# A change to a kernel

A Trainium2 kernel in raw Bass. Each change is traced through the code before it is run; then its result is given, and at the end why.

## The inputs

From the reference program:

~~~python
kernel_name = 'mk_flamingo_gated_d4_seqx_r4_b9c0dd'
~~~

The reference program's inputs, by name, type and shape:

~~~text
x: float32 [4, 1024, 256]
ctx_768: float32 [4, 77, 192]
mask_BxS2_bk0: bool [4, 77]
g_xattn: float32 [4]
g_ffn: float32 [4]
L0_xattn_ln_x_g: float32 [192]
L0_xattn_ln_x_b: float32 [192]
L0_xattn_ln_l_g: float32 [256]
L0_xattn_ln_l_b: float32 [256]
L0_xattn_qn_g: float32 [64]
L0_xattn_kn_g: float32 [64]
L0_xattn_Wq: float32 [256, 256]
L0_xattn_Wkv: float32 [512, 192]
L0_xattn_Wlkv: float32 [512, 256]
L0_xattn_Wo: float32 [256, 256]
L0_xattn_bo: float32 [256]
L0_ffn_router_w: float32 [256, 8]
L0_ffn_router_b: float32 [8]
L0_ffn_expert_w: float32 [8, 256, 256]
L0_ffn_expert_b: float32 [8, 256]
L1_xattn_Wq: float32 [256, 256]
L1_xattn_bq: float32 [256]
L1_xattn_Wk: float32 [192, 256]
L1_xattn_bk: float32 [256]
L1_xattn_Wv: float32 [192, 256]
L1_xattn_bv: float32 [256]
L1_xattn_Wo: float32 [256, 256]
L1_xattn_bo: float32 [256]
L1_ffn_gate_w: float32 [256, 8]
L1_ffn_w1: float32 [8, 256, 128]
L1_ffn_w2: float32 [8, 128, 256]
L1_ffn_w3: float32 [8, 256, 128]
L2_xattn_Wq: float32 [256, 1024]
L2_xattn_Wkv: float32 [192, 2048]
L2_xattn_Wproj: float32 [1024, 256]
L2_xattn_bproj: float32 [256]
L2_ffn_kernel: float32 [256, 256]
L2_ffn_bias: float32 [256]
L2_ffn_a: float32 [256, 16]
L2_ffn_b: float32 [16, 256]
L3_xattn_Wq: float32 [256, 256]
L3_xattn_bq: float32 [256]
L3_xattn_Wk: float32 [192, 256]
L3_xattn_bk: float32 [256]
L3_xattn_Wv: float32 [192, 256]
L3_xattn_bv: float32 [256]
L3_xattn_W1: float32 [256, 512]
L3_xattn_b1: float32 [512]
L3_xattn_W2: float32 [512, 256]
L3_xattn_b2: float32 [256]
L3_ffn_router_w: float32 [8, 256]
L3_ffn_w1: float32 [8, 256, 1024]
L3_ffn_b1: float32 [8, 1024]
L3_ffn_w2: float32 [8, 1024, 256]
L3_ffn_b2: float32 [8, 256]
~~~

## The kernel

This version passes the check below. Parts that the changes do not touch are left out, as marked.

~~~python
from contextlib import ExitStack, contextmanager
import concourse.bass as bass
from concourse import mybir
F32 = mybir.dt.float32
BF16 = mybir.dt.bfloat16
U8 = mybir.dt.uint8
U32 = mybir.dt.uint32
ALU = mybir.AluOpType
ACT = mybir.ActivationFunctionType
AX = mybir.AxisListType
P = 128
B, S, D = 4, 1024, 256
T = S // P
DK = D // P
BLK = 512
NB = S // BLK
TB = BLK // P
M = 77
# ... lines 19 to 21 left out
H0, DH0 = 4, 64
H1, DH1 = 16, 16
H2, DH2 = 16, 64
G = DK
HG = H1 // G
GM = HG * M
CH = [(c * P, min(P, GM - c * P)) for c in range((GM + P - 1) // P)]
# ... lines 29 to 36 left out
COLS, at = {}, 0
# ... lines 38 to 44 left out
def flamingo_kernel(nc, a, out, upto=8):
    ctx = ExitStack()
    with ctx:
        named = []
        def sb(name, shape, dt=F32, stack=ctx):
            named.append(name)
            name = name if stack is ctx else f"{name}_{len(named)}"
            return stack.enter_context(nc.sbuf_tensor(name, shape, dt))
        def sem(name):
            return ctx.enter_context(nc.semaphore(name))
        psum = ctx.enter_context(nc.psum_tensor("psum", [P, 8 * 512], F32))
        def bank(i, n=512):
            return psum[:, 512 * i:512 * i + n]
# ... lines 58 to 64 left out
        def stage(name, count):
            turn[0] ^= 1
            old = sem_banks[1 - turn[0]]
            named.append(name)
            with nc.Block(f"{name}_{len(named)}") as block:
                @block.sync
                def _(sp):
                    sp.sem_clear(range(old[0].num, old[-1].num + 1))
                yield block, sem_banks[turn[0]][:count]
# ... lines 74 to 76 left out
        ident = sb("ident", [P, P])
        ones_bf = sb("ones_bf", [1, P], BF16)
        ones_f = sb("ones_f", [P, P])
        upper = sb("upper", [P, P])
        cols = sb("cols", list(a["cols"].shape))
        rows = sb("rows", list(a["rows"].shape))
        tg = sb("tg", [P, 8])
        neg_half = sb("neg_half", [P, 16])
        rank = sb("rank", [P, T, E])
# ... lines 86 to 92 stand in the diff
        slot = sb("slot", [P, B * T], U32)
        prob = sb("prob", [P, B * T])
        taken = sb("taken", [P, E])
        x = sb("x", [P, T, D])
        xn = sb("xn", [P, T, D])
        xT = sb("xT", [P, DK, S])
        ctxT = sb("ctxT", [P, 2, M])
        cnT = sb("cnT", [P, 2, M])
        ctx_rep = sb("ctx_rep", [P, 2, GM])
        zeros = xn
        arena = ExitStack()
        ctx.enter_context(arena)
        def wsb(name, shape):
            return arena.enter_context(nc.sbuf_tensor(name, shape, F32))
        w0_qkv = wsb("w0_qkv", [P, DK, 3 * D])
        w0_ckv = wsb("w0_ckv", [P, 2, 2 * D])
# ... lines 109 to 131 left out
        def col(name, k=0):
            return cols[:, COLS[name] + k:COLS[name] + k + 1]
        def row(name):
            return rows[:, ROWS[name] * D:(ROWS[name] + 1) * D]
        def load(eng, group, *pairs):
            loads[group] = (sem("load_" + group), 16 * len(pairs))
            for dst, src in pairs:
                eng.dma_start(dst, src).then_inc(loads[group][0], 16)
# ... lines 140 to 146 left out
        with stage("prepare", 9) as (block, (zeroed, selected, tanhed, maxed, absmax, scaled,
                                              rounded, gates, cleared)):
            quant_tmp = ExitStack()
# ... lines 150 to 152 left out
            def _(sp):
# ... lines 154 to 156 left out
                load(sp, "w0", *chunked(w0_qkv, a["w0_qkv"]), *chunked(w0_ckv, a["w0_ckv"]),
# ... lines 158 to 174 left out
                sp.wait_ge(cleared, 1)
# ... lines 176 to 180 left out
            def _(pool):
                n = [0]
                def fill(ap, value):
                    pool.memset(ap, value).then_inc(zeroed, 1)
                    n[0] += 1
                fill(ident[:, :], 0.0)
                fill(upper[:, :], 1.0)
# ... lines 188 to 194 stand in the diff
                fill(neg_half[:, :], -0.5)
                fill(taken[:, :], 0.0)
                fill(ctxT[:, :, :], 1.0)
                for e in range(E):
                    fill(rank[:, :, e:e + 1], float(E - e))
                pool.wait_ge(zeroed, n[0])
                def choose(ap, op, value, base, pattern, mult):
                    pool.affine_select(out=ap, in_=ap, compare_op=op, fill=value, base=base, pattern=pattern,
                                       channel_multiplier=mult).then_inc(selected, 1)
                choose(ident[:, :], ALU.not_equal, 1.0, 0, [[-1, P]], 1)
                choose(upper[:, :], ALU.is_ge, 0.0, 0, [[1, P]], -1)
                choose(head_of_feature[:, :], ALU.is_ge, 0.0, 0, [[-DH1, HG]], 1)
# ... lines 207 to 215 stand in the diff
                pool.partition_all_reduce(kscale[:, 1:2], kscale[:, 0:1], P,
                                          bass.bass_isa.ReduceOp.max).then_inc(absmax, 1)
            @block.scalar
            def _(act):
                loaded(act, "cols")
                act.activation(tg[:, :], cols[:, COLS["gates"]:COLS["gates"] + 8], ACT.Tanh).then_inc(tanhed, 1)
            @block.vector
            def _(dve):
                dve.memset(zeros[:, :, :], 0.0).then_inc(cleared, 1)
                loaded(dve, "rows")
                dve.wait_ge(tanhed, 1)
                for name, g in GATED:
                    dve.tensor_scalar(row(name), row(name), tg[:, g:g + 1], None, ALU.mult).then_inc(gates, 1)
                loaded(dve, "kern")
                dve.tensor_reduce(kscale[:, 0:1], kern[:, :, :], AX.XY, ALU.max,
                                  apply_absolute_value=True).then_inc(maxed, 1)
                dve.wait_ge(absmax, 1)
                dve.tensor_scalar(kscale[:, 2:3], kscale[:, 1:2], 1.0 / 7.0, None, ALU.mult).then_inc(scaled, 1)
                dve.wait_ge(scaled, 1)
                dve.reciprocal(kscale[:, 3:4], kscale[:, 2:3]).then_inc(scaled, 1)
                dve.wait_ge(scaled, 2)
                dve.tensor_scalar(wq8[:, :, :], kern[:, :, :], kscale[:, 3:4], None, ALU.mult).then_inc(scaled, 1)
# ... lines 238 to 245 left out
                dve.tensor_scalar(wq8[:, :, :], wq8[:, :, :], kscale[:, 2:3], None, ALU.mult).then_inc(rounded, 1)
            quant_tmp.close()
        def tiles_of(c):
            return range(c * TB, (c + 1) * TB)
        def tok(t):
            return slice(t * P, (t + 1) * P)
        def blk(c):
            return slice(c * BLK, (c + 1) * BLK)
        def norm_stage(name, bias_row=None, double=False):
            with stage(name, 10) as (block, (stated, varied, added, powed, normed, turned, evac,
                                             biased, s2, s3)), ExitStack() as tmp:
# ... lines 257 to 261 left out
                def _(dve):
                    for r in range(rounds):
                        src = x if r == 0 else xn
                        if r:
                            dve.wait_ge(normed, T * r)
                        for t in range(T):
                            dve.bn_stats(st[:, t, :], src[:, t, :]).then_inc(stated, 1)
# ... lines 269 to 271 left out
                        dve.wait_ge(powed, r + 1)
                        for t in range(T):
                            dve.tensor_scalar(xn[:, t, :], src[:, t, :], mv[:, t, 0:1], rs[:, 1, t:t + 1],
                                              ALU.subtract, ALU.mult).then_inc(normed, 1)
# ... lines 276 to 288 left out
                def _(pe):
                    for c in range(NB):
                        for t in tiles_of(c):
                            pe.wait_ge(normed, T * (rounds - 1) + t + 1)
                            for k in range(DK):
                                pe.transpose(bank(DK * c + k)[:, tok(t % TB)], xn[:, t, tok(k)],
                                             ident[:, :]).then_inc(turned, 1)
                @block.scalar
                def _(act):
                    for c in range(NB):
                        act.wait_ge(turned, DK * TB * (c + 1))
                        for k in range(DK):
                            if double:
                                act.activation(xT[:, k, blk(c)], bank(DK * c + k), ACT.Identity,
                                               bias=col("ln_l_b", k), scale=col("ln_l_g", k)).then_inc(evac, 1)
                            else:
                                act.activation(xT[:, k, blk(c)], bank(DK * c + k), ACT.Copy).then_inc(evac, 1)
        def project_stage(name, o_tok, w, group, chunks, gate, c0=0, count=T):
            with stage(name, 4) as (block, (turned, evac, summed, updated)), ExitStack() as tmp:
# ... lines 308 to 310 left out
                def _(pe):
                    loaded(pe, group)
                    def turn_tile(t):
                        if t >= 2:
                            pe.wait_ge(evac, per * (t - 1))
                        for k in range(chunks):
                            pe.transpose(bank(per * (t % 2) + k // 4)[:, tok(k % 4)], o_tok[:, t, tok(k)],
                                         ident[:, :]).then_inc(turned, 1)
# ... lines 319 to 341 left out
                def _(dve):
                    for t in range(count):
                        dve.wait_ge(summed, t + 1)
                        dve.scalar_tensor_tensor(out=x[:, c0 + t, :], in0=bank(6 + t % 2, D), scalar=tg[:, gate:gate + 1],
                                                 in1=x[:, c0 + t, :], op0=ALU.mult, op1=ALU.add).then_inc(updated, 1)
        def load_stage(b):
            with stage("load", 11) as (block, (xs, cs, ms, stated, added, powed, normed, masked, turned,
# ... lines 349 to 367 left out
                def _(dve):
# ... lines 369 to 372 left out
                    dve.wait_ge(powed, 1)
                    dve.tensor_scalar(c_nrm[:, :], c_tok[:, :], mv[:, 0:1], rs[:, 1:2], ALU.subtract,
                                      ALU.mult).then_inc(normed, 1)
                    dve.wait_ge(ms, 32)
                    dve.tensor_scalar(mask_col[:, :], col_u8[:, :], 1.0, LOW, ALU.subtract,
                                      ALU.mult).then_inc(masked, 1)
                    dve.tensor_scalar(mask_row[:, :], row_u8[:, :], 1.0, LOW, ALU.subtract,
                                      ALU.mult).then_inc(masked, 1)
                    dve.wait_ge(evac, 2)
                    dve.tensor_copy(ctx_rep[:, 0, :].rearrange("p (h m) -> p h m", m=M),
                                    ctxT[:, 0, :].unsqueeze(1).to_broadcast([P, HG, M])).then_inc(rep, 1)
                    dve.tensor_copy(ctx_rep[0:C1 + 1, 1, :].rearrange("p (h m) -> p h m", m=M),
                                    ctxT[0:C1 + 1, 1, :].unsqueeze(1).to_broadcast([C1 + 1, HG, M])
                                    ).then_inc(rep, 1)
                @block.gpsimd
                def _(pool):
                    pool.wait_ge(stated, 2)
                    pool.tensor_scalar(rs[:, 0:1], mv[:, 1:2], EPS, None, ALU.add).then_inc(added, 1)
                    pool.wait_ge(added, 1)
                    pool.tensor_tensor(rs[:, 1:2], rs[:, 0:1], neg_half[0:M, 0:1], ALU.pow).then_inc(powed, 1)
                @block.tensor
                def _(pe):
                    pe.wait_ge(cs, 16)
                    pe.transpose(bank(0, M), c_tok[:, 0:P], ident[0:M, 0:M])
                    pe.transpose(bank(1, M)[0:C1, :], c_tok[:, P:C], ident[0:M, 0:M]).then_inc(turned, 1)
                    pe.wait_ge(normed, 1)
                    pe.transpose(bank(2, M), c_nrm[:, 0:P], ident[0:M, 0:M])
                    pe.transpose(bank(3, M)[0:C1, :], c_nrm[:, P:C], ident[0:M, 0:M]).then_inc(turned, 1)
                @block.scalar
                def _(act):
                    act.wait_ge(turned, 1)
                    act.activation(ctxT[:, 0, :], bank(0, M), ACT.Copy).then_inc(evac, 1)
                    act.activation(ctxT[0:C1, 1, :], bank(1, M)[0:C1, :], ACT.Copy).then_inc(evac, 1)
                    act.wait_ge(turned, 2)
                    act.activation(cnT[:, 0, :], bank(2, M), ACT.Identity, bias=col("ln_x_b", 0),
                                   scale=col("ln_x_g", 0)).then_inc(evac, 1)
                    act.activation(cnT[0:C1, 1, :], bank(3, M)[0:C1, :], ACT.Identity,
                                   bias=col("ln_x_b", 1)[0:C1, :], scale=col("ln_x_g", 1)[0:C1, :]).then_inc(evac, 1)
        NK0 = T + 1
        KEYS0 = S + M
# ... lines 413 to 425 stand in the diff
                    def turn_tile(j):
# ... lines 427 to 447 stand in the diff
                                mm = pe.matmul(bank(2 + j % 2, D), xT[:, k, tok(j)], w0_qkv[:, k, 2 * D:3 * D],
                                               start=(k == 0), stop=(k == DK - 1))
# ... lines 450 to 495 stand in the diff
                        h = 0 if j < T else H0
# ... lines 497 to 511 stand in the diff
                        pool.wait_ge(summed, j + 1)
                        pool.tensor_scalar(fl[0:n, j, h:], ss[0:n, j, h:], 1.0 / DH0, 1e-16, ALU.mult,
                                           ALU.max).then_inc(floored, 1)
# ... lines 515 to 542 stand in the diff
                                           start=True, stop=(w == 512))
# ... lines 544 to 639 stand in the diff
            chain(dve.tensor_reduce(best, value, AX.X, ALU.max))
            chain(dve.tensor_tensor(onehot, value, over(best), ALU.is_equal))
            chain(dve.tensor_tensor(onehot, onehot, rank[:, :, :], ALU.mult))
            chain(dve.tensor_reduce(order, onehot, AX.X, ALU.max))
            chain(dve.tensor_tensor(onehot, onehot, over(order), ALU.is_equal))
        def over(v):
            return v.unsqueeze(2).to_broadcast([P, T, E])
# ... lines 647 to 654 left out
        def moe0_stage():
            with stage("moe0", 10) as (block, (logged, centred, exped, step, weighted, turned, wt_ready,
                                               mm_done, added, bias_done)), ExitStack() as tmp:
# ... lines 658 to 663 left out
                PAIRS = E // 2
                NBK = 5
                @block.tensor
                def _(pe):
                    loaded(pe, "e0")
                    for t in range(T):
                        for k in range(DK):
                            mm = pe.matmul(bank(6)[:, E * t:E * (t + 1)], xT[:, k, tok(t)], r0[:, k, :],
                                           start=(k == 0), stop=(k == DK - 1))
                    mm.then_inc(logged, 1)
                    for t in range(T):
                        for p in range(PAIRS):
# ... lines 676 to 678 left out
                            for k in range(DK):
                                mm = pe.matmul(bank(n % NBK), xT[:, k, tok(t)], e0[:, k, 512 * p:512 * (p + 1)],
                                               start=(k == 0), stop=(k == DK - 1))
                            mm.then_inc(mm_done, 1)
                        if t == 0:
# ... lines 684 to 687 left out
                            mm.then_inc(turned, 1)
# ... lines 689 to 695 left out
                def _(act):
                    act.wait_ge(centred, 1)
                    act.activation(ex[:, :, :], lg[:, :, :], ACT.Exp).then_inc(exped, 1)
# ... lines 699 to 734 left out
        def moe1_stage():
            with stage("moe1", 12) as (block, (logged, centred, exped, step, weighted, up_done, silued, gated_h,
# ... lines 737 to 746 left out
                PAIRS = E // 2
                N = T * PAIRS
# ... lines 749 to 788 left out
                def _(act):
# ... lines 790 to 792 left out
                    def evacuate(n):
                        act.wait_ge(turned, n + 1)
                        if n >= 2:
                            act.wait_ge(down, n - 1)
                        act.activation(gT[:, n % 2, :, :], bank(3 + n % 2, D).rearrange("p (i q) -> p i q", q=P),
                                       ACT.Copy).then_inc(evac, 1)
                    for n in range(N + 2):
                        if n < N:
# ... lines 801 to 804 left out
                            for i in range(2):
                                e = 2 * p + i
                                act.activation(sl[:, n % 2, i, :], bank(n % 3)[:, i * D:i * D + P], ACT.Silu,
                                               scale=wt[:, t, e:e + 1]).then_inc(silued, 1)
# ... lines 809 to 849 left out
        def small_prepare_stage(name, group, wq, wk, wv, bq, qT, qTb, kbd, kbdb, vbig):
            with stage(name, 7) as (block, (q_done, q_evac, k_done, k_evac, v_done, v_evac, ones_done)), \
# ... lines 852 to 876 left out
                def _(act):
                    for i in range(G * NB):
                        g, c = divmod(i, NB)
                        act.wait_ge(q_done, i + 1)
                        act.activation(qT[:, g, blk(c)], bank(i % 2), ACT.Identity,
                                       bias=col(bq, g)).then_inc(q_evac, 1)
# ... lines 883 to 904 left out
                def _(pool):
                    for g in range(G):
                        pool.tensor_copy(vbig[:, :, g, DH1::DH1 + 1], head_of_row[:, :, :])
                    for i in range(G * NB):
                        g, c = divmod(i, NB)
                        pool.wait_ge(q_evac, i + 1)
                        pool.tensor_copy(qTb[:, g, blk(c)], qT[:, g, blk(c)])
        def small_shift_stage(name, qTb, kbdb, shift, clip):
            with stage(name, 5) as (block, (scored, maxed, capped, turned, shifted)), ExitStack() as tmp:
                mx = sb("mx", [P, T, H1], stack=tmp)
# ... lines 915 to 948 left out
                def _(act):
                    for c in range(NB):
                        act.wait_ge(turned, c + 1)
                        act.activation(shift[:, blk(c)], bank(6 + c)[0:H1, :], ACT.Copy,
                                       scale=-1.0).then_inc(shifted, 1)
        def small_attend_stage(name, qT, kbd, vbig, shift, o_tok):
            with stage(name, 5) as (block, (sdone, edone, pv, recd, ok)), ExitStack() as tmp:
                NPT = 4
                pt = sb("pt", [P, NPT, BLK], stack=tmp)
                rc = sb("rc", [P, 2, TB, HG], stack=tmp)
# ... lines 959 to 1022 left out
                pt = sb("pt", [P, NPT, BLK], stack=tmp)
                rc = sb("rc", [P, 2, TB, HG], stack=tmp)
# ... lines 1025 to 1122 left out
                def _(act):
                    act.wait_ge(k_done, 1)
                    for i in range(2):
                        act.activation(kT[:, 4 * i:4 * i + 4, :], bank(i, 4 * M).rearrange("p (j m) -> p j m", m=M),
                                       ACT.Copy).then_inc(k_evac, 1)
                @block.vector
                def _(dve):
                    dve.memset(v_aug[:, :, DH2:DH2 + 1], 1.0)
                    for i in range(2):
                        dve.wait_ge(v_done, i + 1)
                        dve.tensor_copy(v_aug[:, 8 * i:8 * i + 8, 0:DH2],
                                        bank(2 + i)[0:M, :].rearrange("p (h d) -> p h d", d=DH2)).then_inc(v_evac, 1)
                @block.gpsimd
                def _(pool):
                    pool.wait_ge(k_evac, 2)
                    pool.tensor_copy(kTb[:, :, :], kT[:, :, :])
        def attend2_stage(c, qT, qTb, kT, kTb, v_aug, o_tok):
            with stage("attend2", 12) as (block, (q_done, q_evac, q_bf, scored, maxed, turned, shifted, sdone,
                                                  edone, pv, recd, ok)), ExitStack() as tmp:
                mx = sb("mx", [P, TB, H2], stack=tmp)
                shift = sb("shift", [H2, BLK], BF16, stack=tmp)
                NPT = 2
                pt = sb("pt", [M, NPT, BLK], stack=tmp)
                rc = sb("rc", [P, 2, TB], stack=tmp)
                HB = 4
                def head(h):
                    return slice(DH2 * (h % 2), DH2 * (h % 2) + DH2), h // 2
# ... lines 1150 to 1152 left out
                def _(pe):
# ... lines 1154 to 1184 left out
                    def values(h):
# ... lines 1186 to 1198 left out
                def _(act):
# ... lines 1200 to 1202 left out
                    for h in range(H2):
# ... lines 1204 to 1206 left out
                        act.activation(pt[:, h % NPT, :], bank(6 + h % 2)[0:M, :], ACT.Exp,
                                       scale=float(DH2) ** -0.5).then_inc(edone, 1)
# ... lines 1209 to 1250 left out
                def _(act):
                    for c in range(NB):
                        act.wait_ge(a_done, c + 1)
                        act.activation(lowT[:, c, :], bank(c)[0:16, :], ACT.Copy).then_inc(a_evac, 1)
                @block.vector
                def _(dve):
                    for t in range(T):
                        dve.wait_ge(summed, t + 1)
                        dve.scalar_tensor_tensor(out=x[:, t, :], in0=bank(2 + t % 4, D), scalar=tg[:, 6:7],
                                                 in1=x[:, t, :], op0=ALU.mult, op1=ALU.add).then_inc(updated, 1)
# ... lines 1261 to 1306 left out
                def _(dve):
                    for t in range(T):
                        dve.wait_ge(summed, t + 1)
                        dve.scalar_tensor_tensor(out=x[:, t, :], in0=bank(6 + t % 2, D), scalar=tg[:, 3:4],
                                                 in1=x[:, t, :], op0=ALU.mult, op1=ALU.add).then_inc(updated, 1)
# ... lines 1312 to 1317 left out
                before = sb("before", [P, T + 1, E], stack=tmp)
# ... lines 1319 to 1322 left out
                def _(sp):
                    sp.dma_start(residual.rearrange("(b t p) d -> b p t d", p=P, t=T)[bass.ds(b, 1)]
                                 .rearrange("o p t d -> p (o t) d"), x[:, :, :]).then_inc(saved, 16)
                    sp.wait_ge(saved, 16)
# ... lines 1327 to 1339 left out
                def _(act):
                    act.wait_ge(centred, 1)
                    act.activation(ex[:, :, :], lg[:, :, :], ACT.Exp).then_inc(exped, 1)
# ... lines 1343 to 1387 left out
        def expert_stage(e, bufs, mine, nxt):
            w1, w2, b1, b2, tk = bufs[mine]
            with stage("expert", 8) as (block, (loading, turned, evac, up_done, gelued, down, biased, stored)), \
# ... lines 1391 to 1435 left out
                def _(act):
                    for n in range(2 * FC):
                        half, f = divmod(n, FC)
                        act.wait_ge(up_done, n + 1)
                        act.activation(hT[:, f, half * HALF:(half + 1) * HALF], bank(4 + n % 2, HALF), ACT.Gelu,
                                       bias=b1[:, f:f + 1]).then_inc(gelued, 1)
                @block.vector
                def _(dve):
                    for i in range(2 * DK):
                        half, k = divmod(i, DK)
                        dve.wait_ge(turned, i + 1)
                        dve.tensor_copy(tT[:, k, half * HALF:(half + 1) * HALF], bank(i, HALF)).then_inc(evac, 1)
# ... lines 1448 to 1450 left out
        def expert_loads(sp, e, buf, loading):
# ... lines 1452 to 1459 left out
            sp.dma_start(b2[:, :], of(a["L3_ffn_b2"]).to_broadcast([P, D])).then_inc(loading, 16)
        def combine_stage(b):
            with stage("combine", 4) as (block, (xs, indexed, summed, stored)), ExitStack() as tmp:
# ... lines 1463 to 1467 left out
                def _(sp):
                    sp.dma_start(x[:, :, :], residual.rearrange(of_batch, p=P, t=T)[bass.ds(b, 1)]
                                 .rearrange("o p t d -> p (o t) d")).then_inc(xs, 16)
                    sp.wait_ge(summed, T)
# ... lines 1472 to 1475 left out
                def _(dve):
# ... lines 1477 to 1480 left out
                    for t in range(T):
                        dve.wait_ge(fetched[t], b * 16 + 16)
                        dve.scalar_tensor_tensor(out=x[:, t, :], in0=got[:, t, :], scalar=pr[:, t:t + 1],
                                                 in1=x[:, t, :], op0=ALU.mult, op1=ALU.add).then_inc(summed, 1)
                @block.gpsimd
                def _(pool):
                    pool.wait_ge(indexed, 1)
                    for t in range(T):
                        pool.indirect_dma_start(out=got[:, t, :], out_offset=None, in_=slots_out,
                                                in_offset=bass.IndirectOffsetOnAxis(ap=idx[:, t:t + 1], axis=0),
                                                bounds_check=SLOTS - 1, oob_is_err=True).then_inc(fetched[t], 16)
        def small_buffers(stack):
            return (sb("qT1", [P, G, S], stack=stack), sb("qTb1", [P, G, S], BF16, stack=stack),
                    sb("kbd", [P, G, GM], stack=stack), sb("kbdb", [P, G, GM], BF16, stack=stack),
                    sb("vbig", [P, len(CH), G, VW], stack=stack), sb("shift1", [H1, S], BF16, stack=stack))
        with nc.Fori(0, B) as b:
            at_start = turn[0]
            load_stage(b)
# ... lines 1499 to 1505 stand in the diff
                qkv0_stage(qT, kT, qTb, kTb, v_aug)
                attend0_stage(qT, kT, qTb, kTb, v_aug, xn)
            project_stage("project0", xn, w0_o, "w0", DK, 0)
            if upto > 1:
                norm_stage("norm1")
                moe0_stage()
            if upto > 2:
                norm_stage("norm2", bias_row="bo1")
                with ExitStack() as tmp:
# ... lines 1515 to 1522 left out
            if upto > 4:
                norm_stage("norm4", bias_row="bproj")
                with ExitStack() as tmp:
                    kT = sb("kT2", [P, KC2, M], stack=tmp)
                    kTb = sb("kTb2", [P, KC2, M], BF16, stack=tmp)
                    v_aug = sb("v2", [M, H2, DH2 + 1], stack=tmp)
                    qT = sb("qT2", [P, KC2, BLK], stack=tmp)
                    o_tok = sb("o2", [P, TB, H2 * DH2], stack=tmp)
                    kv2_stage(kT, kTb, v_aug)
                    for c in range(NB):
                        with ExitStack() as tmp2:
                            qTb = sb("qTb2", [P, KC2, BLK], BF16, stack=tmp2)
                            attend2_stage(c, qT, qTb, kT, kTb, v_aug, o_tok)
# ... lines 1536 to 1539 left out
            if upto > 6:
                norm_stage("norm6", bias_row="b2_3")
                with ExitStack() as tmp:
# ... lines 1543 to 1553 left out
                    def _(sp):
                        sp.dma_start(out.rearrange("(b t p) d -> b p t d", p=P, t=T)[bass.ds(b, 1)]
                                     .rearrange("o p t d -> p (o t) d"), x[:, :, :]).then_inc(dumped, 16)
                        sp.wait_ge(dumped, 16)
                        for group in loads:
                            loaded(sp, group)
# ... lines 1560 to 1570 left out
                    def _(sp):
                        expert_loads(sp, 0, bufs[0], loading)
                        sp.wait_ge(loading, 16 * 5)
# ... lines 1574 to 1623 left out
~~~

## The check

Each version is built for the chip and then run in the instruction-level simulator with its race detector on. The run must end, and the outputs must be finite and agree with the reference within bounds. A version can fail by a data race, a semaphore race, a deadlock, NaN or inf, wrong values, a read of memory that it has not written, or a refusal by the build. The simulator fills memory that was never written with NaN and refuses most reads of bytes that still belong to an earlier tile.

## Change 1, to the kernel above

~~~diff
--- before.py
+++ after.py
@@ -86,7 +86,6 @@
         head_of_feature = sb("head_of_feature", [P, HG])
         head_of_row = sb("head_of_row", [P, len(CH), HG])
         pick_row = sb("pick_row", [H1, G, GM], BF16)
-        pick0 = sb("pick0", [H0, H0, P], BF16)
         pick2 = sb("pick2", [H2, H2, M], BF16)
         mask_col = sb("mask_col", [M, 1])
         mask_row = sb("mask_row", [1, M], BF16)
@@ -188,7 +187,6 @@
                 fill(head_of_feature[:, :], 1.0)
                 fill(head_of_row[:, :, :], 1.0)
                 fill(pick_row[:, :, :], 0.0)
-                fill(pick0[:, :, :], 0.0)
                 fill(pick2[:, :, :], 0.0)
                 fill(ones_bf[:, :], 1.0)
                 fill(ones_f[:, :], 1.0)
@@ -207,9 +205,8 @@
                 choose(head_of_row[:, :, :], ALU.is_ge, 0.0, 0, [[P, len(CH)], [-M, HG]], 1)
                 choose(pick_row[:, :, :].rearrange("p g (h m) -> p g h m", m=M), ALU.not_equal, 1.0, 0,
                        [[-HG, G], [-1, HG], [0, M]], 1)
-                choose(pick0[:, :, :], ALU.not_equal, 1.0, 0, [[-1, H0], [0, P]], 1)
                 choose(pick2[:, :, :], ALU.not_equal, 1.0, 0, [[-1, H2], [0, M]], 1)
-                pool.wait_ge(selected, 7)
+                pool.wait_ge(selected, 6)
                 choose(head_of_feature[:, :], ALU.is_ge, 0.0, DH1 - 1, [[DH1, HG]], -1)
                 choose(head_of_row[:, :, :], ALU.is_ge, 0.0, M - 1, [[-P, len(CH)], [M, HG]], -1)
                 pool.wait_ge(maxed, 1)
@@ -413,13 +410,16 @@
         def key_rows(j):
             return P if j < T else M
         def qkv0_stage(qT, kT, qTb, kTb, v_aug):
-            with stage("qkv0", 10) as (block, (qk_done, v_done, squared, summed, floored, powed, normed, turned,
-                                               evac, v_evac)), ExitStack() as tmp:
+            with stage("qkv0", 11) as (block, (qk_done, v_done, squared, summed, floored, powed, normed, turned,
+                                               evac, v_evac, cleared)), ExitStack() as tmp:
                 sq = sb("sq", [P, 2, 2 * D], stack=tmp)
                 ss = sb("ss", [P, NK0, 2 * H0], stack=tmp)
                 fl = sb("fl", [P, NK0, 2 * H0], stack=tmp)
                 ri = sb("ri", [P, NK0, 2 * H0], stack=tmp)
                 qk = sb("qk", [P, 2, 2 * D], stack=tmp)
+                QB = 3
+                def qk_bank(j):
+                    return bank((0, 1, 6)[j % QB])
                 @block.tensor
                 def _(pe):
                     loaded(pe, "w0")
@@ -427,21 +427,21 @@
                         n = key_rows(j)
                         pe.wait_ge(normed, j + 1)
                         if j >= 2:
-                            pe.wait_ge(evac, 2 * (j - 1))
+                            pe.wait_ge(evac, j - 1)
                         first = 0 if j < T else DK
                         for i in range(first, 2 * DK):
                             mm = pe.transpose(bank(4 + j % 2)[:, i * P:i * P + n], qk[0:n, j % 2, tok(i)],
                                               ident[0:n, 0:n])
                         mm.then_inc(turned, 1)
                     for j in range(NK0):
-                        n = key_rows(j)
+                        if j >= QB:
+                            pe.wait_ge(normed, j - QB + 1)
+                            pe.wait_ge(squared, j - QB + 1)
                         if j >= 2:
-                            pe.wait_ge(normed, j - 1)
-                            pe.wait_ge(squared, j - 1)
                             pe.wait_ge(v_evac, j - 1)
                         if j < T:
                             for k in range(DK):
-                                mm = pe.matmul(bank(j % 2), xT[:, k, tok(j)], w0_qkv[:, k, 0:2 * D],
+                                mm = pe.matmul(qk_bank(j), xT[:, k, tok(j)], w0_qkv[:, k, 0:2 * D],
                                                start=(k == 0), stop=(k == DK - 1))
                             mm.then_inc(qk_done, 1)
                             for k in range(DK):
@@ -450,46 +450,66 @@
                             mm.then_inc(v_done, 1)
                         else:
                             for k, r in enumerate((P, C1)):
-                                mm = pe.matmul(bank(j % 2)[0:M, D:2 * D], cnT[0:r, k, :], w0_ckv[0:r, k, 0:D],
+                                mm = pe.matmul(qk_bank(j)[0:M, D:2 * D], cnT[0:r, k, :], w0_ckv[0:r, k, 0:D],
                                                start=(k == 0), stop=(k == 1))
                             mm.then_inc(qk_done, 1)
                             for k, r in enumerate((P, C1)):
                                 mm = pe.matmul(bank(2 + j % 2)[0:M, 0:D], cnT[0:r, k, :], w0_ckv[0:r, k, D:2 * D],
                                                start=(k == 0), stop=(k == 1))
                             mm.then_inc(v_done, 1)
-                        if j:
-                            turn_tile(j - 1)
+                        if j >= 2:
+                            turn_tile(j - 2)
+                    turn_tile(NK0 - 2)
                     turn_tile(NK0 - 1)
                 @block.scalar
                 def _(act):
                     def evacuate(j):
                         act.wait_ge(turned, j + 1)
                         n = key_rows(j)
-                        for i in range(2 * DK):
-                            src = bank(4 + j % 2)[:, i * P:i * P + n]
-                            if i < DK and j < T:
-                                act.activation(qT[:, i, tok(j)], src, ACT.Identity,
-                                               scale=col("qn_g"), bias=0.0)
-                            elif i >= DK:
-                                mm = act.activation(kT[:, i - DK, j * P:j * P + n], src, ACT.Identity,
-                                                    scale=col("kn_g"), bias=0.0)
-                                mm.then_inc(evac, 1)
+                        both = bank(4 + j % 2).rearrange("p (i q) -> p i q", q=P)[:, :, 0:n]
+                        if j < T:
+                            act.activation(qT[:, :, tok(j)], both[:, 0:DK, :], ACT.Identity,
+                                           scale=col("qn_g"), bias=0.0)
+                        for i in range(2):
+                            r = slice(DH0 * i, DH0 * (i + 1))
+                            op = act.activation(kT[r, i::2, j * P:j * P + n], both[r, DK:2 * DK, :], ACT.Identity,
+                                                scale=col("kn_g")[r, :], bias=0.0)
+                        op.then_inc(evac, 1)
                     for j in range(NK0):
                         n = key_rows(j)
                         lo = 0 if j < T else D
                         act.wait_ge(qk_done, j + 1)
                         if j >= 2:
                             act.wait_ge(summed, j - 1)
-                        act.activation(sq[0:n, j % 2, lo:], bank(j % 2)[0:n, lo:], ACT.Square).then_inc(squared, 1)
+                        act.activation(sq[0:n, j % 2, lo:], qk_bank(j)[0:n, lo:], ACT.Square).then_inc(squared, 1)
                         act.wait_ge(v_done, j + 1)
                         act.activation(v_aug[0:n, j, :, 0:DH0],
                                        bank(2 + j % 2, D)[0:n, :].rearrange("p (h d) -> p h d", d=DH0),
                                        ACT.Copy).then_inc(v_evac, 1)
-                        if j:
-                            evacuate(j - 1)
+                        if j >= 2:
+                            evacuate(j - 2)
+                    evacuate(NK0 - 2)
                     evacuate(NK0 - 1)
                 @block.vector
                 def _(dve):
+                    def scale_tile(j):
+                        n = key_rows(j)
+                        h = 0 if j < T else H0
+                        dve.wait_ge(powed, j + 1)
+                        if j >= 2:
+                            dve.wait_ge(turned, j - 1)
+                        dve.tensor_tensor(qk[0:n, j % 2, h * DH0:].rearrange("p (h d) -> p h d", d=DH0),
+                                          qk_bank(j)[0:n, h * DH0:].rearrange("p (h d) -> p h d", d=DH0),
+                                          ri[0:n, j, h:].unsqueeze(2).to_broadcast([n, 2 * H0 - h, DH0]),
+                                          ALU.mult).then_inc(normed, 1)
+                    def bf_tile(j):
+                        n = key_rows(j)
+                        dve.wait_ge(evac, j + 1)
+                        if j < T:
+                            dve.tensor_copy(qTb[:, :, tok(j)], qT[:, :, tok(j)])
+                        for i in range(2):
+                            r = slice(DH0 * i, DH0 * (i + 1))
+                            dve.tensor_copy(kTb[r, :, j * P:j * P + n], kT[r, i::2, j * P:j * P + n])
                     dve.memset(v_aug[:, :, :, DH0:DH0 + 1], 1.0)
                     for j in range(NK0):
                         n = key_rows(j)
@@ -497,15 +517,18 @@
                         dve.wait_ge(squared, j + 1)
                         dve.tensor_reduce(ss[0:n, j, h:], sq[0:n, j % 2, h * DH0:].rearrange("p (h d) -> p h d", d=DH0),
                                           AX.X, ALU.add).then_inc(summed, 1)
-                        dve.wait_ge(powed, j + 1)
-                        if j >= 2:
-                            dve.wait_ge(turned, j - 1)
-                        dve.tensor_tensor(qk[0:n, j % 2, h * DH0:].rearrange("p (h d) -> p h d", d=DH0),
-                                          bank(j % 2)[0:n, h * DH0:].rearrange("p (h d) -> p h d", d=DH0),
-                                          ri[0:n, j, h:].unsqueeze(2).to_broadcast([n, 2 * H0 - h, DH0]),
-                                          ALU.mult).then_inc(normed, 1)
+                        if j:
+                            scale_tile(j - 1)
+                        if j >= 3:
+                            bf_tile(j - 3)
+                    scale_tile(NK0 - 1)
+                    for j in range(NK0 - 3, NK0):
+                        bf_tile(j)
                 @block.gpsimd
                 def _(pool):
+                    for i in range(2):
+                        pool.memset(kT[DH0 * (1 - i):DH0 * (2 - i), i::2, :], 0.0).then_inc(cleared, 1)
+                    pool.wait_ge(cleared, 2)
                     for j in range(NK0):
                         n = key_rows(j)
                         h = 0 if j < T else H0
@@ -515,28 +538,28 @@
                         pool.wait_ge(floored, j + 1)
                         pool.tensor_tensor(ri[0:n, j, h:], fl[0:n, j, h:], neg_half[0:n, h:2 * H0],
                                            ALU.pow).then_inc(powed, 1)
-                    pool.wait_ge(evac, 2 * NK0)
-                    for k in range(DK):
-                        pool.tensor_copy(qTb[:, k, :], qT[:, k, :])
-                        pool.tensor_copy(kTb[:, k, 0:KEYS0], kT[:, k, 0:KEYS0])
         def attend0_stage(qT, kT, qTb, kTb, v_aug, o_tok):
             with stage("attend0", 9) as (block, (scored, maxed, turned, shifted, sdone, edone, pv, ok,
                                                  recd)), ExitStack() as tmp:
-                mx = sb("mx", [P, T, H0], stack=tmp)
-                shift = sb("shift", [H0, NB, BLK], BF16, stack=tmp)
+                mx = sb("mx", [P, 2, TB], stack=tmp)
+                shift = sb("shift", [1, 2, BLK], BF16, stack=tmp)
                 NPT = 4
                 pt = sb("pt", [P, NPT, BLK], stack=tmp)
                 rc = sb("rc", [P, 2, TB], stack=tmp)
-                def head(h):
-                    return slice(DH0 * (h % 2), DH0 * (h % 2) + DH0), h // 2
-                N = H0 * NK0
+                UNITS = H0 * NB
+                R = NK0 + 1
+                def unit(u):
+                    return divmod(u, NB)
+                def ring(u, j):
+                    return bank(3 + (u * R + j + 1) % 3)
                 @block.tensor
                 def _(pe):
-                    def score_max(t, h):
-                        r, k = head(h)
-                        n = H0 * t + h
-                        if n:
-                            pe.wait_ge(maxed, n)
+                    def score_max(u, q):
+                        h, c = unit(u)
+                        t = c * TB + q
+                        r, k = slice(DH0 * (h % 2), DH0 * (h % 2 + 1)), h // 2
+                        if u * TB + q:
+                            pe.wait_ge(maxed, u * TB + q)
                         for lo in range(0, KEYS0, 512):
                             w = min(512, KEYS0 - lo)
                             mm = pe.matmul(psum[:, lo:lo + w], qTb[r, k, tok(t)], kTb[r, k, lo:lo + w],
@@ -544,96 +567,91 @@
                         mm = pe.matmul(psum[:, S:S + M], ones_bf[0:1, :], mask_row[0:1, :],
                                        start=False, stop=True)
                         mm.then_inc(scored, 1)
-                    def turn_max(c):
-                        pe.wait_ge(maxed, H0 * TB * (c + 1))
-                        for t in tiles_of(c):
-                            mm = pe.transpose(bank(3, BLK)[0:H0, tok(t % TB)], mx[:, t, :], ident[:, :])
+                    def bank_free(u, j):
+                        turn_ = u * R + j + 1 - 3
+                        if turn_ < 0:
+                            return
+                        v, i = divmod(turn_, R)
+                        if i == 0:
+                            pe.wait_ge(shifted, v + 1)
+                        else:
+                            pe.wait_ge(edone, v * NK0 + i)
+                    def turn_max(u):
+                        pe.wait_ge(maxed, TB * (u + 1))
+                        bank_free(u, -1)
+                        for q in range(TB):
+                            mm = pe.transpose(ring(u, -1)[0:1, tok(q)], mx[:, u % 2, q:q + 1], ident[:, :])
                         mm.then_inc(turned, 1)
-                    def scores(c, i):
-                        h, j = divmod(i, NK0)
-                        r, k = head(h)
-                        n = c * N + i
+                    def scores(u, j):
+                        h, c = unit(u)
                         w = key_rows(j)
-                        if i == 0:
-                            pe.wait_ge(shifted, c + 1)
-                        if n >= 3:
-                            pe.wait_ge(edone, n - 2)
-                        pe.matmul(bank(3 + n % 3)[0:w, :], kT[r, k, j * P:j * P + w], qT[r, k, blk(c)],
+                        if j == 0:
+                            pe.wait_ge(shifted, u + 1)
+                        bank_free(u, j)
+                        pe.matmul(ring(u, j)[0:w, :], kT[:, h, j * P:j * P + w], qT[:, h // 2, blk(c)],
                                   start=True, stop=False)
-                        pe.matmul(bank(3 + n % 3)[0:w, :], pick0[:, h, 0:w], shift[:, c, :],
+                        pe.matmul(ring(u, j)[0:w, :], ones_bf[0:1, 0:w], shift[:, u % 2, :],
                                   start=False, stop=True).then_inc(sdone, 1)
-                    def values(c, i):
-                        h, j = divmod(i, NK0)
-                        n = c * N + i
+                    def values(u, j):
+                        h = unit(u)[0]
+                        n = u * NK0 + j
                         w = key_rows(j)
                         pe.wait_ge(edone, n + 1)
-                        g = c * H0 + h
-                        if j == 0 and g >= 2:
-                            pe.wait_ge(ok, g - 1)
+                        if j == 0 and u >= 2:
+                            pe.wait_ge(ok, u - 1)
                         for q in range(TB):
-                            mm = pe.matmul(bank(6 + g % 2)[:, q * (DH0 + 1):(q + 1) * (DH0 + 1)],
+                            mm = pe.matmul(bank(6 + u % 2)[:, q * (DH0 + 1):(q + 1) * (DH0 + 1)],
                                            pt[0:w, n % NPT, tok(q)], v_aug[0:w, j, h, :],
                                            start=(j == 0 and q == 0), stop=(j == NK0 - 1), skip_group_check=True)
                         mm.then_inc(pv, 1)
-                    for t in tiles_of(0):
-                        for h in range(H0):
-                            score_max(t, h)
+                    for q in range(TB):
+                        score_max(0, q)
                     turn_max(0)
-                    ahead = [(t, h) for t in tiles_of(1) for h in range(H0)]
-                    for c in range(NB):
-                        for i in range(N + 2):
-                            if i < N:
-                                scores(c, i)
-                            if i >= 2:
-                                values(c, i - 2)
-                            if c == 0 and i % 2 == 0 and ahead:
-                                score_max(*ahead.pop(0))
-                        if c == 0:
-                            pe.wait_ge(edone, N)
-                            turn_max(1)
+                    for n in range(UNITS * NK0 + 2):
+                        u, j = divmod(n, NK0)
+                        if u < UNITS:
+                            scores(u, j)
+                        if n >= 2:
+                            values(*divmod(n - 2, NK0))
+                        if u + 1 < UNITS and j % 2 == 1:
+                            score_max(u + 1, j // 2)
+                        if u + 1 < UNITS and j == NK0 - 1:
+                            turn_max(u + 1)
                 @block.scalar
                 def _(act):
-                    for c in range(NB):
-                        for i in range(N):
-                            h, j = divmod(i, NK0)
-                            n = c * N + i
-                            w = key_rows(j)
-                            act.wait_ge(sdone, n + 1)
-                            if n >= NPT:
-                                act.wait_ge(pv, n - NPT + 1)
-                            act.activation(pt[0:w, n % NPT, :], bank(3 + n % 3)[0:w, :], ACT.Exp,
-                                           scale=float(DH0) ** -0.5,
-                                           bias=(mask_col[:, 0:1] if j == T else 0.0)).then_inc(edone, 1)
-                @block.vector
-                def _(dve):
-                    def largest(t, h):
-                        dve.wait_ge(scored, H0 * t + h + 1)
-                        dve.tensor_reduce(mx[:, t, h:h + 1], psum[:, 0:KEYS0], AX.X, ALU.max).then_inc(maxed, 1)
-                    def shift_rows(c):
-                        dve.wait_ge(turned, c + 1)
-                        dve.tensor_scalar(shift[:, c, :], bank(3)[0:H0, :], -1.0, None, ALU.mult).then_inc(shifted, 1)
-                    def outputs(c, h):
-                        g = c * H0 + h
-                        dve.wait_ge(pv, NK0 * (g + 1))
-                        o = bank(6 + g % 2, TB * (DH0 + 1)).rearrange("p (q d) -> p q d", d=DH0 + 1)
-                        dve.reciprocal(rc[:, g % 2, :].unsqueeze(2), o[:, :, DH0:DH0 + 1]).then_inc(recd, 1)
-                        dve.wait_ge(recd, g + 1)
+                    for n in range(UNITS * NK0):
+                        u, j = divmod(n, NK0)
+                        w = key_rows(j)
+                        act.wait_ge(sdone, n + 1)
+                        if n >= NPT:
+                            act.wait_ge(pv, n - NPT + 1)
+                        act.activation(pt[0:w, n % NPT, :], ring(u, j)[0:w, :], ACT.Exp,
+                                       scale=float(DH0) ** -0.5,
+                                       bias=(mask_col[:, 0:1] if j == T else 0.0)).then_inc(edone, 1)
+                @block.vector
+                def _(dve):
+                    def find_shift(u):
+                        for q in range(TB):
+                            dve.wait_ge(scored, u * TB + q + 1)
+                            dve.tensor_reduce(mx[:, u % 2, q:q + 1], psum[:, 0:KEYS0], AX.X,
+                                              ALU.max).then_inc(maxed, 1)
+                        dve.wait_ge(turned, u + 1)
+                        dve.tensor_scalar(shift[:, u % 2, :], ring(u, -1)[0:1, :], -1.0, None,
+                                          ALU.mult).then_inc(shifted, 1)
+                    def outputs(u):
+                        h, c = unit(u)
+                        dve.wait_ge(pv, NK0 * (u + 1))
+                        o = bank(6 + u % 2, TB * (DH0 + 1)).rearrange("p (q d) -> p q d", d=DH0 + 1)
+                        dve.reciprocal(rc[:, u % 2, :].unsqueeze(2), o[:, :, DH0:DH0 + 1]).then_inc(recd, 1)
+                        dve.wait_ge(recd, u + 1)
                         dve.tensor_tensor(o_tok[:, c * TB:(c + 1) * TB, h * DH0:(h + 1) * DH0], o[:, :, 0:DH0],
-                                          rc[:, g % 2, :].unsqueeze(2).to_broadcast([P, TB, DH0]),
+                                          rc[:, u % 2, :].unsqueeze(2).to_broadcast([P, TB, DH0]),
                                           ALU.mult).then_inc(ok, 1)
-                    for t in tiles_of(0):
-                        for h in range(H0):
-                            largest(t, h)
-                    shift_rows(0)
-                    ahead = [(t, h) for t in tiles_of(1) for h in range(H0)]
-                    for h in range(H0):
-                        for _ in range(5 if ahead else 0):
-                            if ahead:
-                                largest(*ahead.pop(0))
-                        outputs(0, h)
-                    shift_rows(1)
-                    for h in range(H0):
-                        outputs(1, h)
+                    find_shift(0)
+                    for u in range(UNITS):
+                        if u + 1 < UNITS:
+                            find_shift(u + 1)
+                        outputs(u)
         def first_largest(chain, dve, value, onehot, best, order):
             def over(v):
                 return v.unsqueeze(2).to_broadcast([P, T, E])
@@ -1499,7 +1517,7 @@
             norm_stage("norm0", bias_row="bo0", double=True)
             with ExitStack() as tmp:
                 qT = sb("qT0", [P, DK, S], stack=tmp)
-                kT = sb("kT0", [P, DK, KEYS0 + 3], stack=tmp)
+                kT = sb("kT0", [P, H0, KEYS0 + 3], stack=tmp)
                 qTb = sb("qTb0", [P, DK, S], BF16, stack=tmp)
                 kTb = sb("kTb0", [P, DK, KEYS0 + 3], BF16, stack=tmp)
                 v_aug = sb("v0", [P, NK0, H0, DH0 + 1], stack=tmp)
~~~

### Trace

1. The hunks, in order.
- Globals: `pick0` goes, with its fill and its `choose`; `selected` wait 7 becomes 6.
- `qkv0_stage` head: 11 semaphores, `cleared` added; `qk_bank(j)` rotates banks 0, 1, 6.
- PE: turns lag two tiles; `evac` counts once per tile; reuse waits use `QB`.
- ACT: one `qT` write per tile, two half-partition `kT` writes; `kT` is indexed by head.
- DVE: `scale_tile` lags one tile, `bf_tile` three; it takes over the bf16 copies from Pool.
- Pool: zeroes the other halves of `kT`; the final copies and their `evac` wait go.
- `attend0_stage`: `mx [P, 2, TB]`, `shift [1, 2, BLK]`, eight units (head, block), a ring of banks 3 to 5 that also holds the max transposes.
- Allocation: `kT0` becomes `[P, H0, KEYS0 + 3]`.

2. Prepare. Does the wait of 6 match? The choices before it are ident, upper, head_of_feature, head_of_row, pick_row, pick2: six. `zeroed` is waited at `n[0]`, which counts itself. The only printed use of `pick0` was in `scores`, now replaced by `ones_bf`, filled with 1.0 here. Left-out lines cannot be searched for the name.

3. Eleven semaphores: `moe1` and `attend2` unpack 12 from the same slice `[:count]`, so 11 exist.

4. Bank reuse in qkv0. Banks are 0, 1, 6 for qk, 2 and 3 for v, 4 and 5 for transposes: disjoint. Tile 3 takes bank 0 from tile 0 after `pe.wait_ge(normed, j - QB + 1)` = 1 and `squared` 1. Tile 8 (bank 6) follows tile 5 after 6 and 6. Within a bank, DVE's `scale_tile(j)` follows ACT's square, since DVE waited `squared` j+1 for its reduce and `powed` follows `summed`. ACT and DVE therefore never read one bank at once; tiles j, j+1, j+2 hold three different banks.

5. Transposes. `turn_tile(2)` reuses bank 4 and waits `evac >= 1`; tile 0 now gives exactly one increment, on the last `kT` activation. The earlier activations of the tile carry none, but the Trainium skill's PSUM page makes the ScalarE queue strict FIFO, so the last one's completion stands for them. `qk[:, j % 2]` is rewritten after `turned >= j - 1`, the turn of tile j-2.

6. Can the lagged loops lock? PE j=2: mm2 (v_evac 1), then turn 0 needs normed 1: DVE's trip 1, after squared 2. ACT trip 2 evacuates tile 0 on turned 1. PE j=3 needs normed 1, squared 1, v_evac 2, then turn 1 needs normed 2: DVE trip 2, after squared 3, ACT's first operation of trip 2. Middle, j=5: turn 3 needs normed 4, from DVE trip 4, which needs squared 5; ACT trip 4 comes after evacuate(1), turned 2, issued in PE trip 3. DVE's earlier `bf_tile(0)` needs evac 1, from ACT trip 2. Last: turn 7 needs normed 8 (DVE trip 8) and evac 6 (tile 5, ACT trip 7); turn 8 needs normed 9, whose `scale_tile(8)` needs turned 7; evac 7 comes from ACT trip 8. ACT then evacuates 7 and 8, and DVE copies 6, 7, 8. No cycle.

7. Layout of `kT`. For i=0, partitions 0:64 of chunks 2 and 3 go to heads 0 and 2; for i=1, 64:128 go to heads 1 and 3. Head h sits at chunk h//2, half h%2, so this agrees. Shapes are [64, 2, n] on both sides, and the scale column is sliced by the same `r`. For tile 8, n=77 and only chunks 2 and 3 were transposed; only they are read.

8. Are the zero halves complete and unraced? Pool zeroes partitions 64:128 of heads 0 and 2 and 0:64 of heads 1 and 3: the exact complement. ACT writes and DVE reads touch other bytes than this memset. An imprecise detector could object to interleaved strides, yet DVE's ones column in `v_aug` already interleaves with unordered ACT writes in the passing kernel, which shows exact footprints. `pool.wait_ge(cleared, 2)` finishes it within the block.

9. bf16 copies. `bf_tile(j)` waits `evac >= j + 1`. `kTb[r, :, ...]` takes `kT[r, i::2, ...]`, restoring chunk layout; columns 0 to 1100 all get written, and `score_max` reads up to `KEYS0` = 1101. Each copy has one SBUF input, so none of them is the two-input instruction of the Vector page's quadrant hang.

10. The ring in attend0. Position is u*10 + j + 1. turn 0 is bank 3; scores (0,0), (0,1) are banks 4, 5; (0,2) returns to bank 3, with turn_ = 0, i = 0: `shifted >= 1`. Unit 1's turn is position 10, bank 4, previous position 7 = score j=6, `edone >= 7`: correct. Score (1,0), position 11, waits edone 8; (1,1) waits 9; (1,2) waits shifted 2. Each names precisely the previous occupant.

11. Progress. Unit u trips j=1, 3, 5, 7 issue the four maxima of u+1; j=8 turns them. DVE does `find_shift(u+1)` after `outputs(u-1)`, which needs pv 9u; the last such value is issued at trip n = 9u+1, before `score_max(u+1, 0)`. That score needs only maxed 4(u+1), left by the preceding `find_shift`. The next, at j=3, needs DVE past `outputs(u-1)`: available. Score (u+1,0) needs shifted u+2, from the turn just issued. Exp n needs pv n-3, while values lag two trips. The tail n=72, 73 issues values 70, 71 only. No lock.

12. Double buffers. Could `shift[(u+1) % 2]` be overwritten while unit u-1 still reads it? DVE has already passed pv 9u, and those values follow every score of u-1. `mx` half u%2 is rewritten after turned u-1, hence after the turn of u-2. Output bank 6+u%2 waits ok u-1, the count of units 0 to u-2.

13. Operands and values. Four fp32 [128,1] transposes fill [1, 512] in one bank; nothing accumulates there. `kT[:, h]` with zeros against `qT[:, h // 2]` gives only head h. `ones_bf[0:1, 0:w]` with `shift` is a bf16 K=1 product starting at partition 0, adding minus the row maximum. Numerator and ones column share it, so it cancels.

14. Space. qT 8192, kT 17664, qTb 4096, kTb 4416, v 9360: 43728 bytes; attend0 adds 32+2048+8192+32 = 10304, total 54032. qkv0 totals 52784. attend2 holds 2464+1232+4160+16384+16384+8192 = 48816 plus 5408 = 54224 over the same globals and weights. The new peak stays below one already placed, and `pick0` freed 1024.

15. Weighing. No fault was met. The riskiest new access is DVE's rewrite of `shift[:, u % 2, :]`, closed by `dve.wait_ge(pv, NK0 * (u + 1))` in the preceding output; next is Pool's interleaved memset, closed by disjoint bytes and the block end. The forecast is that the version passes.

Verdict before the run: it passes the check (chance of passing: 89 in 100).

### Result

The version passed the check.

## Why change 1 passed

A near version failed with a data race:

~~~text
RaceCondition: Serialization hazard (Pool instruction with Q7 core 0 writing SBUF partitions 64-79 then Pool instruction with Q7 core 4 writing SBUF partitions 64-79): the earlier instruction is Pool instruction #50 and engine Pool is only synchronized with Pool instructions through #49 when the current instruction issues; two Q7 cores both reading, or both writing, the same 16 SBUF partitions at the same time can corrupt data and hang the Pool engine (seen on trn2 hardware). Make the Pool engine wait for the earlier instruction's completion before it issues the current one.
Earlier instruction:
[cut]
~~~

From that version to this one (the hunks that bear on the fault; 2 others are left out):

~~~diff
--- before.py
+++ after.py
@@ -411,6 +411,6 @@
             return P if j < T else M
         def qkv0_stage(qT, kT, qTb, kTb, v_aug):
-            with stage("qkv0", 10) as (block, (qk_done, v_done, squared, summed, floored, powed, normed, turned,
-                                               evac, v_evac)), ExitStack() as tmp:
+            with stage("qkv0", 11) as (block, (qk_done, v_done, squared, summed, floored, powed, normed, turned,
+                                               evac, v_evac, cleared)), ExitStack() as tmp:
                 sq = sb("sq", [P, 2, 2 * D], stack=tmp)
                 ss = sb("ss", [P, NK0, 2 * H0], stack=tmp)
@@ -528,5 +528,6 @@
                 def _(pool):
                     for i in range(2):
-                        pool.memset(kT[DH0 * (1 - i):DH0 * (2 - i), i::2, :], 0.0)
+                        pool.memset(kT[DH0 * (1 - i):DH0 * (2 - i), i::2, :], 0.0).then_inc(cleared, 1)
+                    pool.wait_ge(cleared, 2)
                     for j in range(NK0):
                         n = key_rows(j)
~~~

The easiest place to break is the new Pool pair `pool.memset(kT[DH0 * (1 - i):DH0 * (2 - i), i::2, :], 0.0)`. For i=0 its operand starts at partition 64, so Q7 core 0 writes partitions 64-79. For i=1 it starts at 0 and covers 0:64, so it shares no partitions with the first. The next Pool instruction, `pool.tensor_scalar(fl[0:n, j, h:], ...)` with n=128, starts at 0, so core 4 writes partitions 64-79. The bytes differ, but two cores serve the same 16 partitions.

`pool.wait_ge(cleared, 2)`, fed by `.then_inc(cleared, 1)` on both memsets, makes Pool wait for both completions first. The near version lacked the increments and the wait. `pool.wait_ge(summed, j + 1)` did not help, because `summed` comes from DVE work that does not depend on the memsets. Its message fits: core 0, then core 4, on 64-79, with instruction #50 unfinished. The pair is likely the i=0 memset and that first `tensor_scalar`; the message names neither line.

The deciding rule comes from the message. The GPSIMD page adds that program order is no barrier between Q7 cores. The replaced stage had no Pool operand starting at 64. The message reports the hazard on trn2 hardware; this version on a chip: not run.

The trace in hindsight. The forecast was right. Step 8 came closest to deciding it: it quotes `pool.wait_ge(cleared, 2)` and says that wait finishes the memset, but it asks only about overlapping bytes and never about Q7 cores sharing partitions. Step 15 is false where it says the memset is "closed by disjoint bytes and the block end". The bytes of `kT` and `fl` were disjoint in the near version too, and it raced inside the block; the `cleared` wait closes it. The recounted waits, ring positions and byte sums hold. Step 14 rests on `KC2` and the arena, which are left out. The pass settles the waits of steps 6 and 11 and the footprint doubt of step 8 in the simulator.

To carry over. When a Pool instruction on a partial partition range starting away from 0 is added, map its Q7 cores from that start and check that Pool waits for its completion before a Pool instruction with another start puts a different core on the same 16 partitions, both reading or both writing them, even where the bytes are disjoint.
